# A change to a kernel

A Trainium2 kernel in raw Bass. Each change is traced through the code before it is run; then its result is given, and at the end why.

## The inputs

From the reference program:

~~~python
kernel_name = 'mk_gnn_resnorm_d2_gnn_r8_0d7f06'
~~~

The reference program's inputs, by name, type and shape:

~~~text
x: float32 [12500, 128]
src: int32 [212500]
dst: int32 [212500]
edge_attr_128: float32 [212500, 128]
L0_gnn_WQ: float32 [128, 128]
L0_gnn_WK: float32 [128, 128]
L0_gnn_WV: float32 [128, 128]
L0_gnn_WE: float32 [128, 128]
L0_gnn_bn_gamma: float32 [128]
L0_gnn_bn_beta: float32 [128]
L1_gnn_W: float32 [128, 128]
L1_gnn_att_src: float32 [128]
L1_gnn_att_dst: float32 [128]
L1_gnn_bias_gat: float32 [128]
L1_gnn_W1: float32 [128, 128]
L1_gnn_b1: float32 [128]
L1_gnn_g1: float32 [128]
L1_gnn_be1: float32 [128]
L1_gnn_W2: float32 [128, 128]
L1_gnn_b2: float32 [128]
L1_gnn_g2: float32 [128]
L1_gnn_be2: float32 [128]
~~~

## The kernel

This version passes the check below. Parts that the changes do not touch are left out, as marked.

~~~python
from contextlib import ExitStack
import concourse.bass as bass
from concourse import mybir
F32 = mybir.dt.float32
I32 = mybir.dt.int32
ALU = mybir.AluOpType
ACT = mybir.ActivationFunctionType
AX = mybir.AxisListType.X
P = 128
D = 128
H = 8
DH = D // H
N = 12500
E = 212500
G = 512
NG = -(-N // G)
NP = NG * G
T = G // P
NB = NP // P
CE = 512
# ... lines 21 to 27 stand in the diff
W = 64
SG = N // NG
ROW1 = 132
LAST = E - (NC - 1) * CE
FAR_ROW = 32
SHIFTS = N // W + 1
FAR = 1.0e6
MASKED = -1.0e30
NORM_EPS = 1e-5
# ... lines 37 to 42 stand in the diff
SM_EPS = 1e-16
ROW0 = 2 * D + H
SLOPE = 0.2
CLIP = 5.0
assert V % U == 0 and U == B and NG * SG == N and (NG - 5) % 4 == 0 and CR * CJ == NC and LAST <= P and NG % 2 == 1
WQ, WK, WV, WE, W1G, WM1, WM2 = range(7)
(GAMMA0, BETA0, ASRC, ADST, BGAT, B1, G1, BE1, B2, G2, BE2) = range(11)
class Steps:
    def __init__(self, eng, sem, start=0):
        self.eng, self.sem, self.start, self.n = eng, sem, start, 0
# ... lines 53 to 59 left out
    for sem in sems:
# ... lines 61 to 98 left out
def window_base(nc, eng, m, c, j):
    base = eng.value_load(m["base_row"][0:1, bass.ds(c, 1)], min_val=0, max_val=N - 1)
# ... lines 101 to 104 left out
def load_bases(eng, m, regs, c):
    eng.load(regs, m["base_row"][0:1, bass.ds(c, len(regs))])
def known_base(nc, eng, reg):
    return nc.s_assert_within(eng.snap(reg), 0, N - 1, skip_runtime_bounds_check_because="a chunk's base is one of its destinations")
def at(i, n):
    return bass.ds(i * n, n)
def row(ap, i):
    entry = ap[bass.ds(i, 1)]
# ... lines 113 to 115 left out
def landed(i, slot, each, slots):
    return before(i, slot, each, slots) + each
def build(nc, xt, xk, src_cols, dst_rows, dst_cols, edges, weights, vectors, out):
    with ExitStack() as ctx:
        def sb(name, shape, dt=F32):
            return ctx.enter_context(nc.sbuf_tensor(name, shape, dt))
# ... lines 122 to 128 stand in the diff
        m["x1t_table"] = dram("x1t_table", [P, NP])
        m["den_rows"] = dram("den_rows", [H, NP])
        m["inv_rows"] = dram("inv_rows", [H, NP])
        m["den_row1"] = dram("den_row1", [NP])
        m["inv_row1"] = dram("inv_row1", [NP])
        m["local_table"] = dram("local_table", [NC, CE])
        m["base_table"] = dram("base_table", [NC], I32)
        m["far_table"] = dram("far_table", [NC], I32)
        m["acc"] = sb("acc", [P, 2, NP])
# ... lines 138 to 141 left out
        m["ident"] = sb("ident", [P, P])
        m["iota"] = sb("iota", [P, W])
        m["shifts"] = sb("shifts", [P, SHIFTS])
        m["used"] = []
# ... lines 146 to 153 stand in the diff
        m["off"] = sb("off", [P, K, W])
        spare = m["pw"].rearrange("p b k w -> p (b k w)")
        m["rate"] = spare[:, 0:NB]
        m["both"] = spare[:, NB:3 * NB].rearrange("p (n a) -> p n a", a=2)
        m["self_logit"] = spare[:, 3 * NB:4 * NB]
        nodes0(nc, m, xt)
# ... lines 160 to 178 stand in the diff
        cols_i = acc[:, 0, 3 * CJ * CE:3 * CJ * CE + NC * K].bitcast(I32).rearrange("p (c k) -> p c k", k=K)
        nodes_x = acc[:, 1, :].rearrange("p (g k q) -> p g k q", k=T, q=P)
        base_f = sb("base_f", [P, CJ])
        base_i = sb("base_i", [P, CJ], I32)
        far_f = sb("far_f", [P, CJ])
        far_i = sb("far_i", [P, CJ], I32)
        base_all_i = sb("base_all_i", [P, NC], I32)
# ... lines 186 to 194 stand in the diff
        kv_in = m["rows_in"][0:U]
        local_in = [sem(f"local_in{u}") for u in range(4)]
        local_ready, local_stored, line_made = sem("local_ready"), sem("local_stored"), sem("line_made")
        hot_ready, hott_ready = sem("hot_ready"), sem("hott_ready")
        sums_out, turned = sem("sums_out"), sem("spread_and_turned")
        gated, scored = sem("gated"), sem("scored")
        line_split = sem("line_split")
        halves_made = sem("halves_made")
        weighed, valued, summed, added = sem("weighed"), sem("valued"), sem("summed"), sem("added")
# ... lines 204 to 209 stand in the diff
        halves = sb("halves", [P, W])
        kv = sb("kv_g", [P, U, K, ROW0])
        hot = sb("hot", [P, 4, K, W])
        hott = sb("hott", [P, 2, CE // 2])
        prod = sb("prod", [P, CE])
        score = sb("score", [P, 2, K * H])
# ... lines 216 to 222 stand in the diff
        block = ctx.enter_context(nc.Block())
        @block.sync
        def _(sp):
            sp.dma_start(rows_i, dst_rows.rearrange("(p j) e -> p j e", j=CJ)).then_inc(rows_in, 16)
            sp.dma_start(cols_i, dst_cols).then_inc(cols_in, 16)
            def load_src(first, i):
                sp.dma_start(idx[:, i], src_cols[:, bass.ds(first, B * K)]).then_inc(src_in[i], 16)
            def load_edges(c, u):
                sp.dma_start(eat[:, u % 4], edges[bass.ds(c, 1)].rearrange("a d e -> d (a e)")).then_inc(edge_in[u % 4], 16)
# ... lines 232 to 274 stand in the diff
                sp.wait_ge(turned, c + 1)
                if not (peeled and c + 4 >= NC):
                    load_local(c + 4, v)
                    load_edges(c + 4, v)
                    load_window(v, v)
                if v % B == 5 and not (peeled and c + 11 >= NC):
                    sp.wait_ge(kv_in[7], landed(c, v % U, 16 * K, U))
# ... lines 282 to 284 left out
        def _(pool):
            nc.gpsimd.memset(m["ident"][:], 0.0).then_inc(ident_zero, 1)
            pool.wait_ge(ident_zero, 1)
            nc.gpsimd.affine_select(out=m["ident"][:], in_=m["ident"][:], compare_op=ALU.not_equal, fill=1.0,
                                    base=0, pattern=[[-1, P]], channel_multiplier=1).then_inc(made, 1)
            nc.gpsimd.iota(m["iota"][:], pattern=[[1, W]], base=0, channel_multiplier=0,
                           allow_small_or_imprecise_dtypes=True).then_inc(made, 1)
            nc.gpsimd.iota(m["shifts"][:], pattern=[[W, SHIFTS]], base=0, channel_multiplier=0,
# ... lines 293 to 298 left out
            nc.gpsimd.memset(acc[:, 0], 0.0).then_inc(clear, 1)
            def gather(c, v, last=False):
                u, i = v % U, v // B
                if u == 0:
                    pool.wait_ge(src_in[i], landed(c, v, 16, V))
                alone(pool, m["passed"])
                for k in range(-(-LAST // P) if last else K):
                    nc.gpsimd.indirect_dma_start(
                        out=kv[:, u, k, 0:2 * D], out_offset=None, in_=m["kv_table"],
                        in_offset=bass.IndirectOffsetOnAxis(ap=idx[:, i, u * K + k:u * K + k + 1],
                                                            axis=0)).then_inc(kv_in[u], 16)
            for s in range(STAGES):
                pool.wait_ge(kv_stored[s], 16 * (-(-(NG - s) // STAGES)))
            for u in range(U):
                gather(u, u)
            def body(c, v, peeled):
                pool.wait_ge(summed, c + 1 + LEAD)
                gather(c + U, (v + U) % V, peeled and c + U == NC - 1)
            over_chunks(pool, body, NC - U, V)
            pool.wait_ge(made, 5)
            pool.wait_ge(clear, 1)
        @block.tensor
# ... lines 321 to 327 stand in the diff
                        pe.wait_ge(xk_in[piece], 16)
                if g >= 2:
                    pe.wait_ge(taken, 2 * g - 2)
                for k in range(T):
# ... lines 332 to 344 stand in the diff
                if not first:
# ... lines 346 to 352 stand in the diff
                        mm = nc.tensor.matmul(ps_q[:, b, half, at(j, D)], hott[at(half, W), b, at(j, P)], qw[at(half, W), u % 4],
                                              start=True, stop=True)
                if first:
                    mm.then_inc(turned, 1)
            def sum_up(c, u):
                b = u % 2
# ... lines 359 to 364 stand in the diff
                                              start=(j == 0), stop=(j == K // 2 - 1))
                mm.then_inc(summed, 1)
            def turn_sums(c, u):
                b = u % 2
                pe.wait_ge(sums_out, c + 1 + LEAD)
                pe.wait_ge(added, c - 1 + LEAD)
# ... lines 371 to 376 stand in the diff
            def body(c, u, peeled):
                sum_up(c, u)
# ... lines 379 to 390 stand in the diff
                if g >= STAGES:
                    act.wait_ge(kv_stored[g % STAGES], 16 * (g // STAGES))
                for half in range(2):
# ... lines 394 to 405 stand in the diff
                act.wait_ge(turned, c - 1 + LEAD)
                nc.scalar.copy(sums[:, b], ps_sum[:, b, 0:D + H]).then_inc(sums_out, 1)
            def weigh(c, u):
                act.wait_ge(scored, c + 1)
# ... lines 410 to 420 stand in the diff
            do = Steps(dve, step).ordered
            dve.wait_ge(rows_in, 16)
            do(nc.vector.tensor_copy(rows, rows_i))
            do(nc.vector.tensor_scalar(low, rows, 0.0, FAR, ALU.is_lt, ALU.mult))
# ... lines 425 to 428 left out
            do(nc.vector.tensor_tensor(far_f[0:CR, :], far_f[0:CR, :], base_f[0:CR, :], ALU.subtract))
            nc.vector.tensor_copy(far_i[0:CR, :], far_f[0:CR, :]).then_inc(base_ready, 1)
# ... lines 431 to 436 stand in the diff
            dve.wait_ge(base_back, 48)
            do(nc.vector.tensor_copy(base_all[:], base_all_i[:]))
            do(nc.vector.tensor_tensor(m["dst_local"][:], m["dst_local"][:],
                                       base_all[:].unsqueeze(2).to_broadcast([P, NC, K]), ALU.subtract))
# ... lines 441 to 446 left out
            do(nc.vector.tensor_scalar(fold[:], line[:], W - 0.5, float(W), ALU.is_gt, ALU.mult))
            nc.vector.tensor_tensor(line[:], line[:], fold[:], ALU.subtract).then_inc(line_split, 1)
            nc.vector.tensor_tensor(halves[:], m["ident"][:, 0:W], m["ident"][:, W:P], ALU.add).then_inc(halves_made, 1)
            lead(dve, [gated, added], LEAD)
            def one_hot(c, u):
                slots = m["dst_local"][:, bass.ds(c, 1), :].rearrange("p a k -> p (a k)")
                for k in range(K):
                    last = nc.vector.tensor_scalar(hot[:, u % 4, k], m["iota"][:], slots[:, k:k + 1], None, ALU.is_equal)
                last.then_inc(hot_ready, 1)
            def one_hot_turned(c, u):
                dve.wait_ge(local_in[u % 4], landed(c, u % 4, 32, 4))
                nc.vector.tensor_scalar(hott[:, u % 2], local[:, u % 4], line[:], None, ALU.is_equal).then_inc(hott_ready, 1)
            def attend(c, u):
                b = u % 2
                short = 16 * (K - -(-LAST // P)) if isinstance(c, int) and c == NC - 1 else 0
                dve.wait_ge(turned, c + 1)
                dve.wait_ge(kv_in[u], landed(c, u, 16 * K, U) - short)
                nc.vector.tensor_tensor(prod[:].rearrange("p (h k d) -> p h k d", h=2, d=D),
                                        ps_q[:, b].rearrange("p h (k d) -> p h k d", d=D),
                                        kv[:, u, :, 0:D].rearrange("p (h k) d -> p h k d", h=2), ALU.mult).then_inc(mult, 1)
                dve.wait_ge(mult, c * 2 + 1)
                halved = prod[:].rearrange("p (h e) -> p h e", h=2)
                nc.vector.tensor_tensor(halved, halved, ps_eh[:, b], ALU.mult).then_inc(gated, 1)
                dve.wait_ge(gated, c + 1 + LEAD)
                nc.vector.tensor_reduce(score[:, b], prod[:].rearrange("p (h d) -> p h d", d=DH), AX,
                                        ALU.add).then_inc(mult, 1)
                dve.wait_ge(mult, c * 2 + 2)
                nc.vector.tensor_scalar(score[:, b], score[:, b], CLIP, -CLIP, ALU.min, ALU.max).then_inc(scored, 1)
            def value(c, u):
                dve.wait_ge(weighed, c + 1)
                values = kv[:, u, :, D:2 * D].rearrange("p k (h d) -> p k h d", d=DH)
                nc.vector.tensor_tensor(values, values, ps_weights.unsqueeze(3).to_broadcast([P, K, H, DH]),
                                        ALU.mult).then_inc(valued, 1)
            bases = base_registers(dve, regs, U, "dve0_base")
            def add_up(c, u):
                b = u % 2
                window = acc[:, 0:2, bass.ds(known_base(nc, dve, bases[u]), W)]
                dve.wait_ge(turned, c + 1 + LEAD)
# ... lines 485 to 487 left out
            for c in range(3):
                one_hot(c, c)
# ... lines 490 to 501 stand in the diff
                if not (peeled and c + 1 >= NC):
                    attend(c + 1, (u + 1) % U)
                if not (peeled and c + 3 >= NC):
                    one_hot(c + 3, (u + 3) % U)
                    one_hot_turned(c + 3, (u + 3) % U)
                if not (peeled and c + 1 >= NC):
# ... lines 508 to 514 stand in the diff
        ps = lambda name, shape: ctx.enter_context(nc.psum_tensor(name, shape, F32))
        src_in, edge_in, kv_in = sem("far0_src_in"), sem("far0_edge_in"), sem("far0_kv_in")
        hot_ready, turned, copied = sem("far0_hot_ready"), sem("far0_turned"), sem("far0_copied")
        spread, scored, weighed = sem("far0_spread"), sem("far0_scored"), sem("far0_weighed")
# ... lines 519 to 524 stand in the diff
        hot = sb("far0_hot", [P, K, W])
# ... lines 526 to 531 stand in the diff
        def _(sp):
# ... lines 533 to 539 stand in the diff
        @block.gpsimd
        def _(pool):
            def body(c, j, visit):
                pool.wait_ge(src_in, visit * 16)
                alone(pool, m["passed"])
                for k in range(K):
                    nc.gpsimd.indirect_dma_start(
                        out=kv[:, k], out_offset=None, in_=m["kv_table"],
                        in_offset=bass.IndirectOffsetOnAxis(ap=idx[:, k:k + 1], axis=0)).then_inc(kv_in, 16)
            over_far_windows(pool, m, body)
        @block.tensor
        def _(pe):
            def body(c, j, visit):
                pe.wait_ge(edge_in, visit * 32)
# ... lines 554 to 561 stand in the diff
                    nc.tensor.matmul(ps_q[:, k], hott[:, at(k, P)], qw[:], start=True, stop=True)
                for k in range(K):
                    mm = nc.tensor.matmul(ps_eh[:, k], eat[:, at(k, P)], m["w"][:, WE], start=True, stop=True)
                mm.then_inc(spread, 1)
                pe.wait_ge(valued, visit)
                alone(pe, m["passed"])
                for k in range(K):
                    nc.tensor.matmul(ps_sum[:, 0:W], kv[:, k, D:2 * D], hot[:, k], start=(k == 0), stop=(k == K - 1))
                for k in range(K):
                    mm = nc.tensor.matmul(ps_sum[0:H, W:2 * W], pex[:, k], hot[:, k], start=(k == 0), stop=(k == K - 1))
                mm.then_inc(summed, 1)
            over_far_windows(pe, m, body)
        @block.scalar
# ... lines 575 to 581 stand in the diff
        @block.vector
        def _(dve):
            dve.sem_inc(step, 4)
            def body(c, j, visit):
                do = Steps(dve, step, visit * 4).ordered
                do(nc.vector.tensor_tensor(nodes[:], m["iota"][:], m["shifts"][:, bass.ds(j, 1)].to_broadcast([P, W]),
                                           ALU.add))
                nc.vector.tensor_tensor(hot[:], m["dst_local"][:, bass.ds(c, 1), :].rearrange("p a k -> p (a k)")
                                        .unsqueeze(2).to_broadcast([P, K, W]),
                                        nodes[:].unsqueeze(1).to_broadcast([P, K, W]),
# ... lines 592 to 594 left out
                do(nc.vector.tensor_tensor(prod[:], ps_q[:], kv[:, :, 0:D], ALU.mult))
                do(nc.vector.tensor_tensor(prod[:], prod[:], ps_eh[:], ALU.mult))
                do(nc.vector.tensor_reduce(score[:], prod[:].rearrange("p k (h d) -> p (k h) d", d=DH), AX, ALU.add))
# ... lines 598 to 600 left out
                nc.vector.tensor_tensor(values, values, pex[:].unsqueeze(3).to_broadcast([P, K, H, DH]),
                                        ALU.mult).then_inc(valued, 1)
                base = window_base(nc, dve, m, c, j)
                window, weights = m["acc"][:, 0, bass.ds(base, W)], m["acc"][0:H, 1, bass.ds(base, W)]
                dve.wait_ge(summed, visit)
                nc.vector.tensor_tensor(weights, weights, ps_sum[0:H, W:2 * W], ALU.add).then_inc(added, 1)
                nc.vector.tensor_tensor(window, window, ps_sum[:, 0:W], ALU.add).then_inc(added, 1)
# ... lines 608 to 624 left out
def nodes0(nc, m, xt):
    with ExitStack() as ctx:
        done_with, m["used"] = m["used"], []
        sem = lambda name: counted(nc, ctx, m, name)
        sb = lambda name, shape, dt=F32: ctx.enter_context(nc.sbuf_tensor(name, shape, dt))
        ps = lambda name, shape: ctx.enter_context(nc.psum_tensor(name, shape, F32))
        xt_in = [sem(f"xt_in{piece}") for piece in range(len(PIECES))]
        prepared, wt_turned, wt_copied, wa_made, wa_ready = (sem("prepared"), sem("wt_turned"), sem("wt_copied"),
                                                             sem("wa_made"), sem("wa_ready"))
        den_out = [sem(f"den_out{piece}") for piece in range(len(DEN_PIECES))]
        inv_back = [sem(f"inv_back{piece}") for piece in range(len(DEN_PIECES))]
# ... lines 636 to 643 left out
        acc, third, vec, w = m["acc"], m["third"], m["vec"], m["w"]
# ... lines 645 to 648 left out
        mv, scale, shift = sb("bn_mv", [P, 2]), sb("bn_scale", [P, 1]), sb("bn_shift", [P, 1])
# ... lines 650 to 667 left out
        def _(sp):
            for piece in range(len(DEN_PIECES)):
                sp.dma_start(inv_part[piece], den_part[piece]).then_inc(den_out[piece], 16)
            for piece, (first, end) in enumerate(PIECES):
                sp.wait_ge(inv_back[piece], 16)
                sp.dma_start(third[:, first * G:end * G], xt[:, first * G:end * G]).then_inc(xt_in[piece], 16)
# ... lines 674 to 681 left out
        def _(pool):
            for piece, (first, end) in enumerate(PIECES):
                pool.wait_ge(xt_in[piece], 16)
# ... lines 685 to 690 left out
            def put_aside(g):
                pool.wait_ge(scaled, g + 1)
                nc.gpsimd.tensor_copy(both[:, at(g, T)], xl[:, g % 4, :, D:D + 2]).then_inc(aside, 1)
            for g in range(NG):
                pool.wait_ge(ln_var, g + 1)
                one_over_deviation(nc, rate[:, at(g, T)], lvar[:, g % 2], m["power"][:]).then_inc(ln_dev, 1)
# ... lines 697 to 702 left out
        def _(pe):
            nc.tensor.matmul(ps_wide[:, 0, 0:D], w[:, W1G], m["ident"][:], start=True, stop=True).then_inc(wt_turned, 1)
            def spread_inv(g):
                if g >= 2:
                    pe.wait_ge(divided, g - 1)
                nc.tensor.matmul(ps_wide[:, g % 2], heads[:], acc[0:H, 1, at(g, G)], start=True, stop=True).then_inc(inv_spread, 1)
# ... lines 709 to 711 left out
            for piece, (first, end) in enumerate(DEN_PIECES):
                pe.wait_ge(inv_back[piece], 16)
# ... lines 714 to 722 left out
            def variance(g):
# ... lines 724 to 726 left out
                for k in range(T):
                    mm = nc.tensor.matmul(ps_small[:, g % 2, k:k + 1], sq[:, g % 2, at(k, P)], over_d[:], start=True, stop=True)
                mm.then_inc(var_made, 1)
            def multiply(g):
# ... lines 731 to 733 left out
                for k in range(T):
                    mm = nc.tensor.matmul(ps_xl[:, g % 2 * T + k, 0:ROW1], third[:, at(g * T + k, P)], waug[:],
                                          start=True, stop=True)
                mm.then_inc(rows_made, 1)
# ... lines 738 to 749 left out
        def _(act):
            act.wait_ge(wt_turned, 1)
            nc.scalar.copy(w1gt[:], ps_wide[:, 0, 0:D]).then_inc(wt_copied, 1)
            for piece in range(len(DEN_PIECES)):
                act.wait_ge(inverted, piece + 1)
                act.dma_start(den_part[piece], inv_part[piece]).then_inc(inv_back[piece], 16)
            act.wait_ge(ct_ready, 1)
            for g in range(NG):
# ... lines 758 to 761 left out
                nc.scalar.activation(third[:, at(g, G)], ps_wide[:, g % 2], ACT.Identity, bias=ct[:]).then_inc(yc_ready, 1)
        @block.vector
        def _(dve):
            do = Steps(dve, h_step).ordered
            nc.vector.tensor_copy(heads[:].rearrange("p (b d) -> p b d", d=DH),
                                  m["ident"][0:H, 0:H].unsqueeze(2).to_broadcast([H, H, DH])).then_inc(heads_made, 1)
            nc.vector.memset(over_d[:], 1.0 / D).then_inc(prepared, 1)
            nc.vector.tensor_scalar(centre_w[:], m["ident"][:], 1.0 / D, None, ALU.subtract).then_inc(prepared, 1)
            do(nc.vector.memset(waug[:], 0.0))
            do(nc.vector.tensor_copy(waug[:, 0:D], w[:, W1G]))
            def invert(piece):
                dve.wait_ge(den_out[piece], 16)
                nc.vector.reciprocal(inv_part[piece], inv_part[piece]).then_inc(inverted, 1)
            def divide(g):
                part = acc[:, 0, at(g, G)]
                dve.wait_ge(inv_spread, g + 1)
                nc.vector.tensor_tensor(part, part, ps_wide[:, g % 2], ALU.mult).then_inc(divided, 1)
            def slice_stats(g):
                dve.wait_ge(h_ready, g + 1)
                nc.vector.bn_stats(stats[:, g], acc[:, 0, at(g, SG)]).then_inc(counted_slices, 1)
# ... lines 782 to 797 left out
            nc.vector.tensor_tensor(scale[:], dev[:], vec[:, GAMMA0:GAMMA0 + 1], ALU.mult).then_inc(scale_ready, 1)
# ... lines 799 to 804 left out
            def add_eps(g):
# ... lines 806 to 808 left out
                nc.vector.tensor_scalar(lvar[:, g % 2], ps_small[:, g % 2, 0:T], NORM_EPS, None, ALU.add).then_inc(ln_var, 1)
            def scale_rows(g):
# ... lines 811 to 815 left out
                nc.vector.tensor_tensor(xl[:, g % 4], ps_xl[:, at(g % 2, T), 0:ROW1],
                                        rate[:, at(g, T)].unsqueeze(2).to_broadcast([P, T, ROW1]), ALU.mult).then_inc(scaled, 1)
# ... lines 818 to 831 left out
def edges1(nc, m, src_cols):
    with ExitStack() as ctx:
        sem = lambda name: ctx.enter_context(nc.semaphore(name))
        sb = lambda name, shape, dt=F32: ctx.enter_context(nc.sbuf_tensor(name, shape, dt))
        ps = lambda name, shape: ctx.enter_context(nc.psum_tensor(name, shape, F32))
# ... lines 837 to 841 left out
        largest, turned, column = sem("largest"), sem("max_turned_and_spread"), sem("max_column")
# ... lines 843 to 864 left out
        ps_sum = ps("ps_sum1", [P, 2, CE // 2])
# ... lines 866 to 868 left out
        acc, third = m["acc"], m["third"]
# ... lines 870 to 873 left out
        def _(sp):
            def load_src(first, i):
                sp.dma_start(idx[:, i], src_cols[:, bass.ds(first, B * K)]).then_inc(src_in[i], 16)
            bases = base_registers(sp, regs, U, "sp1_base")
            def load_window(u):
                base = known_base(nc, sp, bases[u])
                sp.dma_start(adw[:, u], m["ad_row"][bass.ds(base, W)].partition_broadcast(P)).then_inc(ad_in[u], 16)
# ... lines 881 to 886 left out
            sp.dma_start(m["x1t_table"][:, at(0, G)], x1t[:, 0]).then_inc(x1_stored[0], 16)
# ... lines 888 to 890 left out
            for g in range(1, NG):
                sp.wait_ge(x1_ready, g + 1)
                sp.dma_start(m["x1t_table"][:, at(g, G)], x1t[:, g]).then_inc(x1_stored[g // 5], 16)
            def body(c, u, peeled):
# ... lines 895 to 899 left out
                if u % B == 0 and not (peeled and c + 2 * B >= NC):
                    sp.wait_ge(xl_in[u + B - 1], landed(c, u, 16 * K, V) + past[u + B - 1])
# ... lines 902 to 906 left out
        def _(pool):
            def gather(c, u, last=False):
                if u % B == 0:
                    pool.wait_ge(src_in[u // B], landed(c, u, 16, V))
# ... lines 911 to 923 left out
        def _(pe):
            lead(pe, [summed], LEAD)
            nc.tensor.matmul(ps_tops[0:NB, 0, 0:P], both[:, :, 1], m["ident"][:], start=True, stop=True).then_inc(ad_turned, 1)
            def spread_rate(g):
                if g >= 2:
                    pe.wait_ge(x1_ready, g - 1)
                for k in range(T):
                    mm = nc.tensor.matmul(ps_lg[:, g % 2, at(k, P)], rate[:, g * T + k:g * T + k + 1].to_broadcast([P, P]),
                                          m["ident"][:], start=True, stop=True)
                mm.then_inc(rate_spread, 1)
            def spread_self(g):
# ... lines 935 to 937 left out
                for k in range(T):
                    mm = nc.tensor.matmul(ps_lg[:, 2 + g % 2, at(k, P)],
# ... lines 940 to 958 left out
                nc.tensor.matmul(ps_top[0:W, u % 2, 0:P], top[:, u % 2], m["ident"][:], start=True, stop=True).then_inc(turned, 1)
            def spread_max(c, u):
                pe.wait_ge(column, c + 1)
                mm = nc.tensor.matmul(ps_max[:, u % 2, 0:W], col[:, u % 2:u % 2 + 1].to_broadcast([W, P]),
# ... lines 963 to 985 left out
        def _(act):
# ... lines 987 to 995 left out
            bases = base_registers(act, regs, V + 2, "act1_base")
            def weigh(c, u, j, first=False):
                b = u % 2
                base = known_base(nc, act, bases[j])
# ... lines 1000 to 1029 left out
        def _(dve):
# ... lines 1031 to 1074 left out
            bases = base_registers(dve, regs, U + 2, "dve1_base")
# ... lines 1076 to 1138 left out
def far_windows1(nc, m, src_cols):
    with ExitStack() as ctx:
        sem = lambda name: ctx.enter_context(nc.semaphore(name))
        sb = lambda name, shape, dt=F32: ctx.enter_context(nc.sbuf_tensor(name, shape, dt))
        ps = lambda name, shape: ctx.enter_context(nc.psum_tensor(name, shape, F32))
        ones_set = sem("far1_ones_set")
        src_in, ad_in, xl_in = sem("far1_src_in"), sem("far1_ad_in"), sem("far1_xl_in")
        summed_logit, largest, turned = sem("far1_summed_logit"), sem("far1_largest"), sem("far1_turned")
# ... lines 1147 to 1156 left out
        ps_top, ps_max, ps_sum = ps("far1_ps_top", [P, G]), ps("far1_ps_max", [P, G]), ps("far1_ps_sum", [P, CE])
        acc, third = m["acc"], m["third"]
        block = ctx.enter_context(nc.Block())
        @block.sync
        def _(sp):
            def body(c, j, visit):
                sp.dma_start(idx[:], src_cols[:, at(c, K)]).then_inc(src_in, 16)
                base = window_base(nc, sp, m, c, j)
# ... lines 1165 to 1178 left out
        def _(pe):
            pe.wait_ge(ones_set, 1)
            def body(c, j, visit):
                pe.wait_ge(largest, visit)
                alone(pe, m["passed"])
                nc.tensor.transpose(ps_top[0:W, 0:P], top[:], m["ident"][:]).then_inc(turned, 1)
                pe.wait_ge(column, visit)
                nc.tensor.matmul(ps_max[:, 0:W], col[:].to_broadcast([W, P]), m["ident"][0:W, 0:W],
                                 start=True, stop=True).then_inc(spread, 1)
# ... lines 1188 to 1190 left out
                for k in range(K):
                    mm = nc.tensor.matmul(ps_sum[:, W:2 * W], ones[:], pw[:, k], start=(k == 0), stop=(k == K - 1))
# ... lines 1193 to 1195 left out
        def _(act):
            def body(c, j, visit):
# ... lines 1198 to 1202 left out
                base = window_base(nc, act, m, c, j)
# ... lines 1204 to 1209 left out
        def _(dve):
            nc.vector.memset(ones[:], 1.0).then_inc(ones_set, 1)
            dve.sem_inc(step, 6)
            def body(c, j, visit):
# ... lines 1214 to 1225 left out
                base = window_base(nc, dve, m, c, j)
# ... lines 1227 to 1240 left out
def nodes1(nc, m, out):
    with ExitStack() as ctx:
        sem = lambda name: ctx.enter_context(nc.semaphore(name))
        sb = lambda name, shape, dt=F32: ctx.enter_context(nc.sbuf_tensor(name, shape, dt))
        ps = lambda name, shape: ctx.enter_context(nc.psum_tensor(name, shape, F32))
        acc, vec, w, third = m["acc"], m["vec"], m["w"], m["third"]
# ... lines 1247 to 1267 left out
        scale, shift, dev = sb("scale1", [P, 2]), sb("shift1", [P, 2]), sb("dev1", [P, 2])
# ... lines 1269 to 1304 left out
        def _(pe):
# ... lines 1306 to 1320 left out
            for g in range(NG):
# ... lines 1322 to 1327 left out
                for k in range(T):
                    nc.tensor.matmul(ps_y[:, g % 4, k], third[:, at(g * T + k, P)], centre2[:], start=True, stop=False)
                    mm = nc.tensor.matmul(ps_y[:, g % 4, k], r[:, g % 4, at(k, P)], centre1[:], start=False, stop=True)
                mm.then_inc(y_turned, 1)
        @block.scalar
        def _(act):
            def hidden(g):
                if g >= 4:
                    act.wait_ge(lin2, g - 3)
                nc.scalar.activation(r[:, g % 4, 0:SG], acc[:, 0, at(g, SG)], ACT.Relu, bias=shift[:, 0:1],
                                     scale=scale[:, 0:1]).then_inc(relu_ready, 1)
# ... lines 1339 to 1350 left out
            def last_relu(g):
                if g >= 4:
                    act.wait_ge(y_turned, g - 3)
                nc.scalar.activation(r[:, g % 4], acc[:, 1, at(g, G)], ACT.Relu, bias=shift[:, 1:2],
                                     scale=scale[:, 1:2]).then_inc(h_ready, 1)
# ... lines 1356 to 1371 left out
            nc.vector.tensor_scalar(centre1[:], m["ident"][:], 1.0 / D, None, ALU.subtract).then_inc(centres_made, 1)
            nc.vector.tensor_scalar(centre2[:], m["ident"][:], 1.0 / D, 2.0, ALU.subtract, ALU.mult).then_inc(centres_made, 1)
# ... lines 1374 to 1473 left out
~~~

## The check

Each version is built for the chip and then run in the instruction-level simulator with its race detector on. The run must end, and the outputs must be finite and agree with the reference within bounds. A version can fail by a data race, a semaphore race, a deadlock, NaN or inf, wrong values, a read of memory that it has not written, or a refusal by the build. The simulator fills memory that was never written with NaN and refuses most reads of bytes that still belong to an earlier tile.

## Change 1, to the kernel above

~~~diff
--- before.py
+++ after.py
@@ -21,7 +21,7 @@
 K = CE // P
 U, V = 8, 16
 B = 8
-STAGES = 3
+STAGES = 4
 NC = -(-(-(-E // CE)) // V) * V
 CR = 104
 CJ = NC // CR
@@ -37,6 +37,7 @@
 PIECES = ((0, 3), (3, 12), (12, NG))
 DEN_PIECES = ((0, 2), (2, 9), (9, 17), (17, NG))
 XK_PIECES = ((0, 2), (2, 6), (6, 11), (11, 18), (18, NG))
+CLEAR_PIECES = ((0, 8), (8, 15), (15, 20), (20, NG))
 LEAD = 2
 DMA_LEAD = 16
 ATTN_EPS = 1e-6
@@ -122,7 +123,6 @@
         def dram(name, shape, dt=F32):
             return nc.dram_tensor(name, shape, dt, kind="Internal").ap()
         m = {}
-        m["q_table"] = dram("q_table", [NP, D])
         m["kv_table"] = dram("kv_table", [NP, 2 * D])
         m["xl_table"] = dram("xl_table", [NP, ROW1])
         m["ad_row"] = dram("ad_row", [NP])
@@ -146,8 +146,8 @@
         m["passed"] = ctx.enter_context(nc.semaphore("passed"))
         m["rows_in"] = [ctx.enter_context(nc.semaphore(f"rows_in{i}")) for i in range(V)]
         m["power"] = sb("power", [P, T])
-        edges0(nc, m, xk, src_cols, dst_rows, dst_cols, edges, weights, vectors)
-        far_windows0(nc, m, src_cols, edges)
+        edges0(nc, m, xt, xk, src_cols, dst_rows, dst_cols, edges, weights, vectors)
+        far_windows0(nc, m, xt, src_cols, edges)
         m["third"] = sb("third", [P, NP])
         m["raw"] = sb("raw", [P, 4, K, W])
         m["pw"] = sb("pw", [P, 2, K, W])
@@ -160,19 +160,19 @@
         edges1(nc, m, src_cols)
         far_windows1(nc, m, src_cols)
         nodes1(nc, m, out)
-def edges0(nc, m, xk, src_cols, dst_rows, dst_cols, edges, weights, vectors):
+def edges0(nc, m, xt, xk, src_cols, dst_rows, dst_cols, edges, weights, vectors):
     with ExitStack() as ctx:
         sem = lambda name: counted(nc, ctx, m, name)
         sb = lambda name, shape, dt=F32: ctx.enter_context(nc.sbuf_tensor(name, shape, dt))
         ps = lambda name, shape: ctx.enter_context(nc.psum_tensor(name, shape, F32))
         acc = m["acc"]
-        weights_in, rows_in, cols_in = sem("weights_in"), sem("rows_in"), sem("cols_in")
+        kv_weights_in, weights_in, rows_in, cols_in = sem("kv_weights_in"), sem("weights_in"), sem("rows_in"), sem("cols_in")
         xk_in = [sem(f"xk_in{piece}") for piece in range(len(XK_PIECES))]
         base_ready, base_stored, base_back = sem("base_ready"), sem("base_stored"), sem("base_back")
         ident_zero, made, step, scratch_free = sem("ident_zero"), sem("made"), sem("pro_step"), sem("scratch_free")
         projected, taken = sem("projected"), sem("taken")
         kv_stored = [sem(f"kv_stored{s}") for s in range(STAGES)]
-        q_stored = [sem(f"q_stored{s}") for s in range(2)]
+        q_scaled, q_made, q_kept = sem("q_scaled"), sem("q_made"), sem("q_kept")
         rows = acc[0:CR, 0, 0:CJ * CE].rearrange("p (j e) -> p j e", e=CE)
         low = acc[0:CR, 0, CJ * CE:2 * CJ * CE].rearrange("p (j e) -> p j e", e=CE)
         rows_i = acc[0:CR, 0, 2 * CJ * CE:3 * CJ * CE].bitcast(I32).rearrange("p (j e) -> p j e", e=CE)
@@ -186,9 +186,7 @@
         base_all = sb("base_all", [P, NC])
         far_row = sb("far_row", [P, NC + 1])
         kv_out = sb("kv_out", [P, STAGES, T, 2 * D])
-        q_out = sb("q_out", [P, 2, T, D])
         kv_rows = m["kv_table"].rearrange("(g p k) d -> g p (k d)", k=T, p=P)
-        q_rows = m["q_table"].rearrange("(g p k) d -> g p (k d)", k=T, p=P)
         src_in = [sem(f"src_in{i}") for i in range(2)]
         edge_in = [sem(f"edge_in{u}") for u in range(4)]
         window_in = [sem(f"window_in{u}") for u in range(4)]
@@ -204,6 +202,7 @@
         mult, clear = sem("mult"), sem("cleared")
         idx = sb("idx", [P, 2, B * K], I32)
         eat = sb("eat", [P, 4, CE])
+        xw = sb("xw", [P, 4, W])
         qw = sb("qw", [P, 4, D])
         local = sb("local", [P, 4, CE // 2])
         line, fold = sb("line", [P, 1]), sb("fold", [P, 1])
@@ -216,7 +215,9 @@
         sums = sb("sums", [P, 2, D + H])
         ps_pair = ps("ps_pair", [P, 2, 2, CE])
         ps_eh, ps_q = ps_pair[:, :, :, 0:CE // 2], ps_pair[:, :, :, CE // 2:CE]
-        ps_sum = ps("ps_sum", [P, 2, CE // 2])
+        ps_sums = ps("ps_sum", [P, CE])
+        ps_sum = ps_sums[:, 0:2 * (D + H)].rearrange("p (b d) -> p b d", d=D + H)
+        ps_own = ps_sums[:, 2 * (D + H):2 * (D + H) + D]
         ps_turn = ps("ps_turn", [P, 2, CE])
         ps_weights = ps("ps_weights", [P, CE])[:, 0:K * H].rearrange("p (k h) -> p k h", h=H)
         regs = ctx.enter_context(ExitStack())
@@ -232,43 +233,43 @@
             bases = base_registers(sp, regs, V, "sp0_base")
             def load_window(u, j):
                 base = known_base(nc, sp, bases[j])
-                for half in range(2):
-                    sp.dma_start(qw[at(half, W), u % 4], m["q_table"][bass.ds(base, W), :]).then_inc(window_in[u % 4], 16)
+                sp.dma_start(xw[:, u % 4], xt[:, bass.ds(base, W)]).then_inc(window_in[u % 4], 16)
             def load_local(c, u):
                 for half in range(2):
                     sp.dma_start(local[at(half, W), u % 4], m["local_table"][bass.ds(c, 1), at(half, CE // 2)]
                                  .partition_broadcast(W)).then_inc(local_in[u % 4], 16)
             load_src(0, 0)
             load_src(B * K, 1)
+            def store_kv(g):
+                sp.wait_ge(taken, 2 * g + 2)
+                sp.dma_start(kv_rows[g], kv_out[:, g % STAGES].rearrange("p k d -> p (k d)")).then_inc(kv_stored[g % STAGES], 16)
+            for g in range(3):
+                store_kv(g)
             sp.wait_ge(base_ready, 1)
             sp.dma_start(m["base_table"].rearrange("(p j) -> p j", j=CJ), base_i[0:CR, :]).then_inc(base_stored, 16)
             sp.dma_start(m["far_table"].rearrange("(p j) -> p j", j=CJ), far_i[0:CR, :]).then_inc(base_stored, 16)
-            def store_kv(g):
-                sp.wait_ge(taken, 2 * g + 2)
-                sp.dma_start(kv_rows[g], kv_out[:, g % STAGES].rearrange("p k d -> p (k d)")).then_inc(kv_stored[g % STAGES], 16)
+            for g in range(3, 6):
+                store_kv(g)
             sp.wait_ge(local_ready, 1)
             sp.dma_start(m["local_table"].rearrange("(p j) e -> p j e", j=CJ), low).then_inc(local_stored, 16)
-            for g in range(6):
+            for g in range(6, 9):
                 store_kv(g)
             sp.wait_ge(base_stored, 32)
             sp.dma_start(m["base_row"][0:1, 0:NC], m["base_table"].unsqueeze(0)).then_inc(base_back, 16)
             sp.dma_start(m["base_row"][FAR_ROW:FAR_ROW + 1, 0:NC], m["far_table"].unsqueeze(0)).then_inc(base_back, 16)
             sp.dma_start(base_all_i[:], m["base_table"].partition_broadcast(P)).then_inc(base_back, 16)
-            for g in range(6, NG):
+            for g in range(9, NG - 4):
+                store_kv(g)
+            sp.wait_ge(base_back, 48)
+            load_bases(sp, m, bases[0:4], 0)
+            for u in range(4):
+                load_window(u, u)
+            for g in range(NG - 4, NG):
                 store_kv(g)
             sp.wait_ge(local_stored, 16)
             for u in range(4):
                 load_local(u, u)
                 load_edges(u, u)
-            for g in range(NG):
-                sp.wait_ge(taken, 2 * NG + g + 1)
-                sp.dma_start(q_rows[g], q_out[:, g % 2].rearrange("p k d -> p (k d)")).then_inc(q_stored[g % 2], 16)
-            sp.wait_ge(base_back, 48)
-            for s in range(2):
-                sp.wait_ge(q_stored[s], 16 * ((NG + 1 - s) // 2))
-            load_bases(sp, m, bases[0:4], 0)
-            for u in range(4):
-                load_window(u, u)
             def body(c, v, peeled):
                 if v == 0:
                     load_bases(sp, m, bases[0:V - 4] if peeled else bases, c + 4)
@@ -321,7 +322,7 @@
         def _(pe):
             lead(pe, [summed], LEAD)
             wkv = m["w"][:, WK:WV + 1, :].rearrange("p a d -> p (a d)")
-            pe.wait_ge(weights_in, 32)
+            pe.wait_ge(kv_weights_in, 16)
             for g in range(NG):
                 for piece, (first, end) in enumerate(XK_PIECES):
                     if g == first:
@@ -332,13 +333,16 @@
                     mm = nc.tensor.matmul(ps_pair[:, g % 2, k // 2, at(k % 2, 2 * D)], nodes_x[:, g, k], wkv, start=True, stop=True)
                     if k % 2 == 1:
                         mm.then_inc(projected, 1)
-            for g in range(NG):
-                pe.wait_ge(taken, 2 * NG - 2 + g // 2 * 2 if g < 4 else 2 * NG + g - 3)
-                for k in range(T):
-                    mm = nc.tensor.matmul(ps_pair[:, 1 - g % 4 // 2, g % 2, at(k, D)], nodes_x[:, g, k], m["w"][:, WQ], start=True, stop=True)
-                mm.then_inc(projected, 1)
             pe.wait_ge(made, 5)
-            pe.wait_ge(taken, 3 * NG)
+            pe.wait_ge(weights_in, 48)
+            pe.wait_ge(q_scaled, 1)
+            pe.wait_ge(taken, 2 * NG)
+            def make_q(c, u):
+                pe.wait_ge(window_in[u % 4], landed(c, u % 4, 16, 4))
+                if isinstance(c, int) and 0 < c < 3:
+                    pe.wait_ge(q_kept, c)
+                nc.tensor.matmul(ps_own, xw[:, u % 4].unsqueeze(1).to_broadcast([P, 2, W]), m["w"][:, WQ],
+                                 start=True, stop=True).then_inc(q_made, 1)
             def spread_out(c, u, first=False):
                 b = u % 2
                 pe.wait_ge(edge_in[u % 4], landed(c, u % 4, 16, 4))
@@ -346,7 +350,7 @@
                     pe.wait_ge(gated, c - 1 + LEAD)
                 for k in range(K):
                     nc.tensor.matmul(ps_eh[:, b, k // 2, at(k % 2, D)], eat[:, u % 4, at(k, P)], m["w"][:, WE], start=True, stop=True)
-                pe.wait_ge(window_in[u % 4], landed(c, u % 4, 32, 4))
+                pe.wait_ge(q_kept, c + 1)
                 pe.wait_ge(hott_ready, c + 1)
                 for j in range(K // 2):
                     for half in range(2):
@@ -359,6 +363,7 @@
                 pe.wait_ge(hot_ready, c + 1)
                 pe.wait_ge(valued, c + 1)
                 pe.wait_ge(sums_out, c - 1 + LEAD)
+                pe.wait_ge(q_kept, min(c + 3, NC) if isinstance(c, int) else c + 3)
                 for j in range(K // 2):
                     for half in range(2):
                         mm = nc.tensor.matmul(ps_sum[at(half, W), b, 0:D + H], hot[:, u % 4, half * 2 + j], kv[:, u, half * 2 + j, D:ROW0],
@@ -371,6 +376,8 @@
                 nc.tensor.matmul(ps_turn[:, b, 0:W], sums[:, b, 0:D], halves[:], start=True, stop=True)
                 nc.tensor.matmul(ps_turn[0:H, b, W:2 * W], sums[:, b, D:D + H], halves[:],
                                  start=True, stop=True).then_inc(turned, 1)
+            for c in range(3):
+                make_q(c, c)
             pe.wait_ge(halves_made, 1)
             spread_out(0, 0, True)
             spread_out(1, 1, True)
@@ -379,12 +386,17 @@
                 if not (peeled and c + 2 >= NC):
                     spread_out(c + 2, (u + 2) % U)
                 turn_sums(c, u)
+                if not (peeled and c + 3 >= NC):
+                    make_q(c + 3, (u + 3) % U)
             over_chunks(pe, body, NC, U)
         @block.scalar
         def _(act):
-            act.dma_start(m["w"][:], weights).then_inc(weights_in, 16)
+            act.dma_start(m["w"][:, WK:WV + 1], weights[:, WK:WV + 1]).then_inc(kv_weights_in, 16)
             for piece, (first, end) in enumerate(XK_PIECES):
                 act.dma_start(acc[:, 1, first * G:end * G], xk[:, first * G:end * G]).then_inc(xk_in[piece], 16)
+                if piece == 1:
+                    act.dma_start(m["w"][:, WQ], weights[:, WQ]).then_inc(weights_in, 16)
+                    act.dma_start(m["w"][:, WE:], weights[:, WE:]).then_inc(weights_in, 16)
             act.dma_start(m["vec"][:], vectors).then_inc(weights_in, 16)
             lead(act, [sums_out], LEAD)
             for g in range(NG):
@@ -394,12 +406,6 @@
                     act.wait_ge(projected, 2 * g + half + 1)
                     nc.scalar.activation(kv_out[:, g % STAGES, 2 * half:2 * half + 2].rearrange("p k d -> p (k d)"),
                                          ps_pair[:, g % 2, half], ACT.Identity).then_inc(taken, 1)
-            for g in range(NG):
-                if g >= 2:
-                    act.wait_ge(q_stored[g % 2], 16 * (g // 2))
-                act.wait_ge(projected, 2 * NG + g + 1)
-                nc.scalar.activation(q_out[:, g % 2].rearrange("p k d -> p (k d)"), ps_pair[:, 1 - g % 4 // 2, g % 2],
-                                     ACT.Identity, scale=DH ** -0.5).then_inc(taken, 1)
             def keep_sums(c, u):
                 b = u % 2
                 act.wait_ge(summed, c + 1 + LEAD)
@@ -410,11 +416,18 @@
                 scores = score[:, u % 2].rearrange("p (k h) -> p k h", h=H)
                 nc.scalar.activation(kv[:, u, :, 2 * D:ROW0], scores, ACT.Exp)
                 nc.scalar.activation(ps_weights, scores, ACT.Exp).then_inc(weighed, 1)
+            def keep_q(c, u):
+                act.wait_ge(q_made, c + 1)
+                nc.scalar.copy(qw[:, u % 4], ps_own).then_inc(q_kept, 1)
+            for c in range(3):
+                keep_q(c, c)
             weigh(0, 0)
             def body(c, u, peeled):
                 keep_sums(c, u)
                 if not (peeled and c + 1 >= NC):
                     weigh(c + 1, (u + 1) % U)
+                if not (peeled and c + 3 >= NC):
+                    keep_q(c + 3, (u + 3) % U)
             over_chunks(act, body, NC, U)
         @block.vector
         def _(dve):
@@ -431,6 +444,8 @@
             dve.wait_ge(base_ready, 1)
             nc.vector.tensor_tensor(low, rows, base_f[0:CR, :].unsqueeze(2).to_broadcast([CR, CJ, CE]),
                                     ALU.subtract).then_inc(local_ready, 1)
+            dve.wait_ge(weights_in, 48)
+            nc.vector.tensor_scalar(m["w"][:, WQ], m["w"][:, WQ], DH ** -0.5, None, ALU.mult).then_inc(q_scaled, 1)
             dve.wait_ge(cols_in, 16)
             do(nc.vector.tensor_copy(m["dst_local"][:], cols_i))
             dve.sem_inc(scratch_free, 1)
@@ -490,12 +505,13 @@
             dve.wait_ge(line_split, 1)
             one_hot_turned(0, 0)
             one_hot_turned(1, 1)
-            dve.wait_ge(projected, 3 * NG)
-            nc.vector.memset(acc[:, 1], ATTN_EPS).then_inc(clear, 1)
+            for first, end in CLEAR_PIECES:
+                dve.wait_ge(projected, 2 * end)
+                nc.vector.memset(acc[:, 1, first * G:end * G], ATTN_EPS).then_inc(clear, 1)
             attend(0, 0)
             one_hot_turned(2, 2)
             value(0, 0)
-            dve.wait_ge(clear, 2)
+            dve.wait_ge(clear, 1 + len(CLEAR_PIECES))
             def body(c, u, peeled):
                 if u == 0:
                     load_bases(dve, m, bases, c)
@@ -508,7 +524,7 @@
                     value(c + 1, (u + 1) % U)
                 add_up(c, u)
             over_chunks(dve, body, NC, U)
-def far_windows0(nc, m, src_cols, edges):
+def far_windows0(nc, m, xt, src_cols, edges):
     with ExitStack() as ctx:
         sem = lambda name: counted(nc, ctx, m, name)
         sb = lambda name, shape, dt=F32: ctx.enter_context(nc.sbuf_tensor(name, shape, dt))
@@ -519,6 +535,7 @@
         valued, summed, added, step = sem("far0_valued"), sem("far0_summed"), sem("far0_added"), sem("far0_step")
         idx = sb("far0_idx", [P, K], I32)
         eat = sb("far0_eat", [P, CE])
+        xw = sb("far0_xw", [P, W])
         qw = sb("far0_qw", [W, D])
         kv = sb("far0_kv", [P, K, 2 * D])
         nodes = sb("far0_nodes", [P, W])
@@ -526,6 +543,7 @@
         hott = sb("far0_hott", [W, CE])
         prod, score, pex = sb("far0_prod", [P, K, D]), sb("far0_score", [P, K * H]), sb("far0_pex", [P, K, H])
         ps_hott = ps("far0_ps_hott", [P, CE])
+        ps_own = ps("far0_ps_own", [P, CE])
         ps_eh, ps_q, ps_sum = ps("far0_ps_eh", [P, K, D]), ps("far0_ps_q", [P, K, D]), ps("far0_ps_sum", [P, CE])
         block = ctx.enter_context(nc.Block())
         @block.sync
@@ -533,7 +551,7 @@
             def body(c, j, visit):
                 sp.dma_start(idx[:], src_cols[:, at(c, K)]).then_inc(src_in, 16)
                 base = window_base(nc, sp, m, c, j)
-                sp.dma_start(qw[:], m["q_table"][bass.ds(base, W), :]).then_inc(edge_in, 16)
+                sp.dma_start(xw[:], xt[:, bass.ds(base, W)]).then_inc(edge_in, 16)
                 sp.dma_start(eat[:], edges[bass.ds(c, 1)].rearrange("a d e -> d (a e)")).then_inc(edge_in, 16)
                 sp.wait_ge(added, visit * 2)
             over_far_windows(sp, m, body)
@@ -554,8 +572,8 @@
                 pe.wait_ge(hot_ready, visit)
                 alone(pe, m["passed"])
                 for k in range(K):
-                    mm = nc.tensor.transpose(ps_hott[0:W, at(k, P)], hot[:, k], m["ident"][:])
-                mm.then_inc(turned, 1)
+                    nc.tensor.transpose(ps_hott[0:W, at(k, P)], hot[:, k], m["ident"][:])
+                nc.tensor.matmul(ps_own[0:W, 0:D], xw[:], m["w"][:, WQ], start=True, stop=True).then_inc(turned, 1)
                 pe.wait_ge(copied, visit)
                 alone(pe, m["passed"])
                 for k in range(K):
@@ -575,7 +593,8 @@
         def _(act):
             def body(c, j, visit):
                 act.wait_ge(turned, visit)
-                nc.scalar.copy(hott[:], ps_hott[0:W, :]).then_inc(copied, 1)
+                nc.scalar.copy(hott[:], ps_hott[0:W, :])
+                nc.scalar.copy(qw[:], ps_own[0:W, 0:D]).then_inc(copied, 1)
                 act.wait_ge(scored, visit)
                 nc.scalar.activation(pex[:].rearrange("p k h -> p (k h)"), score[:], ACT.Exp).then_inc(weighed, 1)
             over_far_windows(act, m, body)
~~~

### Trace

1. Hunks in order.
- STAGES becomes 4: `kv_out` gets four slots, `kv_stored` four semaphores.
- `CLEAR_PIECES` is new.
- `q_table` is dropped; `xt` goes to `edges0` and `far_windows0`.
- Semaphores: `kv_weights_in`, `q_scaled`, `q_made`, `q_kept` in; `q_stored` out.
- `q_out` goes; `xw [P,4,64]` comes.
- `ps_sum` is repacked at pitch 136 and shares its tensor with `ps_own`.
- SP: windows come from `xt`; stores are interleaved with base traffic; windows load before the last four stores.
- PE: the Q projection is replaced by `make_q`; `sum_up` and `spread_out` get `q_kept` waits.
- ACT: weights come in three DMAs; the Q evacuation goes; `keep_q` is added.
- DVE: WQ is scaled in place; the clear of `acc[:, 1]` goes in four pieces.
- far0: `xw`, `ps_own`, one matmul and one copy are added.

2. Store ring. NG = 25. Pool waits `16 * (-(-(NG - s) // STAGES))`: 7, 6, 6, 6 stores for s = 0..3. Groups 0, 4, ..., 24 are seven and each other class is six, so the counts are exact. ACT at g = 4 waits `kv_stored[0]` at 16 (store 0), at g = 7 `kv_stored[3]` at 16 (store 3), and at g = 24 `kv_stored[0]` at 96 (store 20).

3. Can SP block the ring? Stores 0..2 need only `taken` 2, 4, 6. SP then waits `base_ready`, which DVE makes from `rows_in`, loaded by SP's first DMA; no projection is involved. Store 3 follows, which ACT needs at g = 7. `local_ready` comes from DVE right after `base_ready`. `base_stored` and `base_back` are completions of DMAs already issued by SP. The new DVE wait `weights_in, 48` comes after `local_ready` and needs only ACT DMAs that have no wait before them. No cycle appears.

4. Weights. `kv_weights_in` counts one DMA and PE waits 16 before `wkv`. `weights_in` counts WQ, `WE:` and `vec`, 48 in all; PE and DVE wait for the full 48. The three slices 1:3, 0 and 3: cover all seven matrices. DVE's in-place scale follows its 48 and PE's first WQ read follows `q_scaled, 1`. During the scale PE may read only WK and WV, which are other bytes. The scale `DH ** -0.5` was applied once at evacuation and is now applied once in the weight; far0 uses the same scaled weight.

5. Window values. `nodes0` loads `xt[:, first * G:end * G]` up to column 12800, in node order, so `xt` holds the width. The largest base is 12499 and the window ends at 12563. In `make_q` the stationary `xw` is [128, 2, 64] with a zero step, that is 128 columns, and the moving WQ is [128, 128]. Output row half*64 + w is node base + w, which is what `qw[at(half, W), u % 4]` held before through two DMAs. A zero-step stationary operand is an ordinary element step after dim 0, which the Trainium skill's SBUF page allows for every later dim.

6. PSUM space. `ps_pair` 4, `ps_sums` 1, `ps_turn` 2, `ps_weights` 1: eight banks. `ps_own` is columns 272..399 of 512. far0 has five banks. SBUF grows by 4096 - 4096 + 1024 bytes in edges0, which is small.

7. Does `ps_own` in the bank of `ps_sum` collide? The Trainium skill's PSUM page makes a PE write beside an ACT read in one bank and quadrant an error. LEAD is 2.
- First trip: `make_q(0)`; `make_q(1)` waits `q_kept` 1; `make_q(2)` waits 2; `sum_up(0)` waits 3, so `keep_q(2)` has finished.
- `turn_sums(0)` waits `sums_out, 3`, two of which are lead, so `keep_sums(0)` has finished; then `make_q(3)` writes. No earlier ACT read of the bank remains.
- Middle, c = 100: `sum_up` waits 103, so `keep_q(102)` is over; `turn_sums(100)` waits for `keep_sums(100)`; `make_q(103)` writes; `sum_up(101)` waits 104.
- Last: NC = 416; c = 415 waits `min(418, 416)`; 416 is reached because `keep_q(415)` runs in trip 412.
Every pair is ordered.

8. Does `make_q` with `start=True` destroy a partial sum? It clears the bank's bits in all quadrants. `sum_up` issues both j steps for both halves without another matmul between them, and the halves lie in different quadrants. Matmuls complete in program order, so no group is open when `make_q` runs.

9. Deadlock in the loop. ACT trip c: `keep_sums(c)`, `weigh(c+1)`, `keep_q(c+3)`. PE trip c: `sum_up(c)`, `spread_out(c+2)`, `turn_sums(c)`, `make_q(c+3)`. `spread_out(c+2)` needs `q_kept` c+3, which `sum_up(c)` already waited for. `weigh(c+1)` needs DVE's `attend(c+1)`, which waits `turned, c + 2`. Two first spreads plus turns 0..c-1 give c+2, and `spread_out(c+1)` precedes turn c-1. So `keep_q(c+3)` is reached before `sum_up(c+1)` needs it. The prologue has `keep_q` 0..2 ahead of `weigh(0, 0)`, as `spread_out` needs.

10. Slot reuse. `xw[u % 4]` for c + 4 is loaded after `sp.wait_ge(turned, c + 1)`. At c = 3 that is 4, i.e. turn 1, and `make_q(3)` was issued after turn 0 and before turn 1. At c = 0, value 1 means `spread_out(0)`, which follows `make_q(2)`. `window_in` now gets 16 a load, and `landed(c, u % 4, 16, 4)` agrees. `qw` slot of c+3 was last read by `spread_out(c-1)`, before `make_q(c+3)` on PE, and `keep_q` waits `q_made, c + 4`.

11. Piecewise clear. Two `projected` increments come per group. Piece (0, 8) waits 16, which is group 7's second half; the last waits 50, the total. `nodes_x` group g is columns g*512 on, so each piece clears only columns already read. `clear` totals 1 + 4 = 5, which DVE awaits. Can Pool's closing `pool.wait_ge(clear, 1)` be met by DVE's increment? Pool gets there after its `summed` waits for late chunks, which follow `value` of those chunks, after DVE's wait for 5. All increments are therefore already in.

12. far0. `edge_in` still gets two DMAs, and PE waits `visit * 32` before reading `xw`. The last matmul carries `turned`, after the transposes in PE order. ACT makes two copies and the second carries `copied`; ScalarE's queue is strict FIFO, and PE waits `copied` before `hott` and `qw`. `sp.wait_ge(added, visit * 2)` keeps the next `xw` load behind the reads. The banks of `ps_hott` and `ps_own` differ.

13. SP's early windows need `base_row`: `sp.wait_ge(base_back, 48)` stands before `load_bases`. The removed `q_stored` waits went with the `q_table` reads; far0 reads `xt`, an input, so no printed reader of `q_table` remains.

14. Weighing. No fault was found. The riskiest access is `make_q` writing the bank that ACT reads, closed by `pe.wait_ge(q_kept, min(c + 3, NC) ...)` together with `pe.wait_ge(sums_out, c + 1 + LEAD)`. What remains open is the builder's acceptance of the three-dimensional stationary operand, and unseen lines. The forecast is a pass.

Verdict before the run: it passes the check (chance of passing: 86 in 100).

### Result

The version was refused by the build.

~~~text
AssertionError: matmul: the stationary operand (lhsT) lowers to [[256, 128], [0, 2], [1, 64]], which must be a [K, M] pattern with exactly one free dimension (got 3 dims including the partition dim); slice or rearrange lhsT so its free dims merge (the compiler back end: "RHS AP can only have one free dimension")
  line 149, in build: edges0(nc, m, xt, xk, src_cols, dst_rows, dst_cols, edges, weights, vectors)
  line 321, in edges0: @block.tensor
  line 380, in _: make_q(c, c)
  line 344, in make_q: nc.tensor.matmul(ps_own, xw[:, u % 4].unsqueeze(1).to_broadcast([P, 2, W]), m["w"][:, WQ],
~~~

## Trying a fix

The build refuses the stationary operand of the single matmul in `make_q`. `xw` is [P, 4, W], so a partition row is 256 elements; `xw[:, u % 4].unsqueeze(1).to_broadcast([P, 2, W])` lowers to [[256, 128], [0, 2], [1, 64]]: 128 partitions, a repeat of 2 with step 0, and 64 columns. A step of 0 and a step of 1 over 64 cannot merge, so two free dimensions remain where one is allowed. The change's new `make_q` line set this off, at the first call, `make_q(c, c)`. A repair that leaves `keep_q` as it is must still put the same 64 node rows at partitions 0 to 63 and 64 to 127 of `ps_own`, with one `q_made` increment after both. Two matmuls on the plain slice do that without more SBUF or a second window load. The far matmul already takes the plain `xw[:]`.

~~~diff
--- before.py
+++ after.py
@@ -342,6 +342,7 @@
                 if isinstance(c, int) and 0 < c < 3:
                     pe.wait_ge(q_kept, c)
-                nc.tensor.matmul(ps_own, xw[:, u % 4].unsqueeze(1).to_broadcast([P, 2, W]), m["w"][:, WQ],
-                                 start=True, stop=True).then_inc(q_made, 1)
+                for half in range(2):
+                    mm = nc.tensor.matmul(ps_own[at(half, W)], xw[:, u % 4], m["w"][:, WQ], start=True, stop=True)
+                mm.then_inc(q_made, 1)
             def spread_out(c, u, first=False):
                 b = u % 2
~~~

Each stationary operand is now [128, 64] with one free dimension. The outputs start at partitions 0 and 64, as the halves of `ps_sum` already do, so each `start=True` covers its own quadrants. Matmuls complete in order, so the increment on the second covers both and `q_made` still rises by one a chunk. No space is added. The remaining risk is a second fault hidden by the refusal, in the semaphore counts or the left-out lines; a pass is more likely. Chance of passing: 84 in 100.

The patched version passed the check.

The run confirms that two matmuls on the plain slice `xw[:, u % 4]` pass the build and the check; the patched version was not run on a chip. The patch cures the fault and leaves the waits, the `q_made` count and the rest of the change as they were. It gives up only the single matmul for both halves, so `make_q` issues two. No other printed stationary operand needs mending.

## Why change 1 failed

The deciding rule comes from the message: lhsT must be a [K, M] pattern with exactly one free dimension. Two free dimensions merge only when the outer step equals the extent of the inner run, and a repeat of step 0 in front of a run does not. Before the change no matmul made both copies of the window: two DMAs from `q_table` filled the halves of `qw`.

On a chip. The build refuses this version, so no program exists and nothing reaches a chip.

The trace in hindsight. Step 5 met the deciding line and closed it wrongly: "A zero-step stationary operand is an ordinary element step after dim 0, which the Trainium skill's SBUF page allows for every later dim." That page explains where an operand's partitions come from and how later dims address a row; the number of free dims in a matmul's stationary operand is a separate question. The trace assumed that an encodable pattern is accepted, and step 14 then listed the builder's acceptance as open.

The printed code gave a warning, not the rule. Other stationary broadcasts, `rate[:, g * T + k:g * T + k + 1].to_broadcast([P, P])` and `col[:].to_broadcast([W, P])`, keep one free dimension. So does `wkv`, a moving operand, through `rearrange("p a d -> p (a d)")`. The new operand was the only printed stationary one with a repeat in front of a run.

The patched version passed with the other counts unchanged, such as `clear` at 5 and `weights_in` at 48, which agrees with the trace's recount of them.

To carry over. When a change makes a matmul's stationary operand with `unsqueeze` and `to_broadcast`, write out its step and count pairs and check that the free dims merge into one. A zero-step repeat in front of a longer run does not merge, and this builder refuses it.
